# A change to a kernel

A Trainium2 kernel in raw Bass. Each change is traced through the code before it is run; then its result is given, and at the end why.

## The inputs

From the reference program:

~~~python
kernel_name = 'mk_flamingo_gated_d2_seqx_r4_7173f2'
~~~

The reference program's inputs, by name, type and shape:

~~~text
x: float32 [16, 128, 256]
ctx_1024: float32 [16, 128, 256]
mask_Bx1xS2_bk0: bool [16, 1, 128]
g_xattn: float32 [2]
g_ffn: float32 [2]
L0_ffn_Wg: float32 [256, 8]
L0_ffn_W_in: float32 [8, 256, 1024]
L0_ffn_W_out: float32 [8, 512, 256]
L1_xattn_Wq: float32 [256, 256]
L1_xattn_bq: float32 [256]
L1_xattn_Wk: float32 [256, 256]
L1_xattn_bk: float32 [256]
L1_xattn_Wv: float32 [256, 256]
L1_xattn_bv: float32 [256]
L1_ffn_gate_w: float32 [8, 256]
L1_ffn_w1: float32 [8, 256, 1024]
L1_ffn_w2: float32 [8, 1024, 256]
~~~

## The kernel

This version passes the check below. Parts that the changes do not touch are left out, as marked.

~~~python
import math
from contextlib import ExitStack
import numpy as np
import concourse.bass as bass
from concourse import mybir
ALU = mybir.AluOpType
ACT = mybir.ActivationFunctionType
AX = mybir.AxisListType
F32 = mybir.dt.float32
F32R = mybir.dt.float32r
BF16 = mybir.dt.bfloat16
I32 = mybir.dt.int32
U32 = mybir.dt.uint32
U8 = mybir.dt.uint8
P = 128
NB, S, D = 16, 128, 256
T = NB * S
DC = D // P
E, K = 8, 2
QB = 4
NQ = NB // QB
QN = QB * P
NG = K * NB
F0 = 512
F1 = 1024
CAP = math.ceil(K * T / E * 1.25)
CT = CAP // P
TILES0 = E * CT
TILES1 = K * T // P + E - 1
NA = max(TILES0, TILES1 + 1)
HALF = CAP // 2
FB0 = F0 // P
FB1 = F1 // P
PIECES = 4
STEPS0 = 2 * FB0
LN_EPS = 1e-5
NEG = -1.0e30
WIN = DC * 2 * F0
WOUT0 = F0 // P * D
WOUT1 = F1 // P * D
SCALE = 1.0 / math.sqrt(D)
_at, CF = 0, {}
for _n, _w in (("ident", P), ("decay", P), ("causal", P), ("reset", E * NG), ("iota_e", E), ("iota_a", NA),
               ("trash", NA), ("part", 1), ("eps", 1), ("group1", NG),
               ("before", P), ("ones", P), ("iota", P)):
    CF[_n] = (_at, _at + _w)
    _at += _w
CF_W = _at
CB = {"before": (0, P), "ones": (P, 2 * P), "iota": (2 * P, 3 * P)}
def constants():
    f = np.zeros((P, CF_W), np.float32)
    r = np.arange(P)
    def put(name, value):
        f[:, slice(*CF[name])] = value
    put("ident", np.eye(P))
    lag = r[None, :] - r[:, None]
    put("decay", np.where(lag >= 0, np.float64(np.float32(0.9)) ** np.maximum(lag, 0), 0.0))
    put("causal", np.where(r[None, :] <= r[:, None], 0.0, NEG))
    put("reset", np.tile(np.arange(NG) > 0, E)[None, :])
# ... lines 60 to 67 left out
    put("iota", r[None, :])
    return f
def build(nc, x, ctxt, mask, g_xattn, g_ffn, wg0, w_in, w_out, wq, bq, wk, bk, wvT, bv, wg1T, w1, w2, cf_d, out):
    with ExitStack() as ctx:
        def sb(name, shape, dt=F32):
            return ctx.enter_context(nc.sbuf_tensor(name, shape, dt))
        def sem(name):
            return ctx.enter_context(nc.semaphore(name))
        xn_rows = [nc.dram_tensor(f"xn_rows{layer}", [T, D], F32) for layer in (0, 1)]
        y_rows = [nc.dram_tensor(f"y_rows{layer}", [K * T + NA * P, D], F32) for layer in (0, 1)]
# ... lines 78 to 89 left out
        xhi, xlo = (sb(n, [P, DC, CAP], F32R) for n in ("xhi", "xlo"))
        hhi, hlo = (sb(n, [P, FB0 * CAP], F32R) for n in ("hhi", "hlo"))
        bias_at = flat(cx[:, 0:NB // 2, :])
        xg = sb("xg", [P, 2 * CT, D])
# ... lines 94 to 117 left out
        rr = sb("rr", [P, 4, NB])
        xflat = flat(xg[:, :, :])
        oha = xflat[:, 0:NG * NA].rearrange("p (g a) -> p g a", g=NG)
        ring = sb("ring", [P, NG * NA])
        rhs_a = ring[:, :].bitcast(BF16).rearrange("p (g a) -> p g a", g=NG)
        ga = ring[:, 0:4 * HALF].rearrange("p (n c) -> p n c", n=4)
        ohb = flat(ys[:, :, :])[:, 0:NG * P // 2].bitcast(BF16).rearrange("p (g n) -> p g n", g=NG)
        inv = sb("inv", [P, 4, NA])
# ... lines 126 to 133 left out
        def context_at(name, q):
            flat_at = (flat(xT[:, :, :]) if name == "cT again" else flat(ys[:, QB:2 * QB, :])) if q % 2 else \
                raw[:, WIN + WOUT0:WIN + WOUT0 + DC * QN]
            return flat_at.rearrange("p (c n) -> p c n", c=DC)
        wkqT = xflat[:, NG * NA:NG * NA + DC * D].rearrange("p (c d) -> p c d", c=DC)
        bk_wide = xflat[:, NG * NA + DC * D:NG * NA + DC * (D + P)].rearrange("p (c n) -> p c n", c=DC)
        bq_wide, u_wide = (ys[:, 2 * QB + n, :].rearrange("p (c n) -> p c n", c=DC) for n in range(2))
        xn0 = xflat[:, 0:QB * D].rearrange("p (b d) -> p b d", b=QB)
        prb, pT = (xflat[:, QB * D + n * QN:QB * D + (n + 1) * QN].rearrange("p (b s) -> p b s", b=QB)
                   for n in range(2))
        att = sb("att", [P, 2, 4, QB])
        def psum(name):
            return ctx.enter_context(nc.psum_tensor(name, [P, 2, 512], F32))
        PA, PB, PC, PD = psum("PA"), psum("PB"), psum("PC"), psum("PD")
        def c(name):
            return cf[:, CF[name][0]:CF[name][1]]
        ident, decay = c("ident"), c("decay")
        before, ones_b, iota_b = (cb[:, a:b] for a, b in (CB["before"], CB["ones"], CB["iota"]))
        def bank0(par, t):
            return PB[:, (par * CT + t) % 2, 0:D].rearrange("p (c n) -> p c n", c=DC)
        def hid_at(h, s):
            half, fb = divmod(s, FB0)
            return h[:, fb * CAP + half * HALF:fb * CAP + (half + 1) * HALF]
        def yk(layer, q, k):
            if layer == 0:
                rows = ys[:, 0:K * QB, :] if q % 2 else cx[:, NB // 2:NB, :]
                return rows[:, k * QB:(k + 1) * QB, :]
            return cx[:, (2 * (q % 2) + k) * QB:(2 * (q % 2) + k + 1) * QB, :]
        cf_in, cb_ready, g_in, small_in, mask_in = (sem(n) for n in ("cf_in", "cb_ready", "g_in", "small_in", "mask_in"))
        x_in = [sem(f"x_in{q}") for q in range(NQ)]
        ctx_in = [sem(f"ctx_in{q}") for q in range(NQ)]
        zero_ready, zero_out = sem("zero_ready"), sem("zero_out")
        sq_ready, ret_done, ret_used = sem("sq_ready"), sem("ret_done"), sem("ret_used")
        evac_ready, evac_done = sem("evac_ready"), sem("evac_done")
        v_ready = sem("v_ready")
        var_ready, sd_ready = sem("var_ready"), sem("sd_ready")
        coef_ready, xn0_ready, wide_ready, pad_ready = (sem(n) for n in (
            "coef_ready", "xn0_ready", "wide_ready", "pad_ready"))
# ... lines 172 to 178 left out
        win_in, wout_in = [[sem(f"{n}{layer}") for layer in (0, 1)] for n in ("win_in", "wout_in")]
        win_hi, win_lo, wout_hi, wout_lo = [[sem(f"{n}{layer}") for layer in (0, 1)] for n in (
            "win_hi", "win_lo", "wout_hi", "wout_lo")]
        g0_in = [sem(f"g0_in{s}") for s in range(2 * CT)]
        s0_out = [sem(f"s0_out{s}") for s in range(2 * CT)]
        xt0_done, xt0_hi, xt0_lo, hid0_done, gelu_done, hid0_used, h0_hi, h0_lo = (sem(n) for n in (
            "xt0_done", "xt0_hi", "xt0_lo", "hid0_done", "gelu_done", "hid0_used", "h0_hi", "h0_lo"))
        y0_done, y0_evac, ys0_free = sem("y0_done"), sem("y0_evac"), sem("ys0_free")
        y_in = [sem(f"y_in{q}") for q in range(2)]
# ... lines 188 to 200 left out
        for t in range(NQ + 2):
            for n, q in (("cT", t), ("w", t), ("gT", t), ("xT", t - 2)):
                if 0 <= q < NQ and (n != "w" or t == 0):
                    EV1[n, q] = len(EV1) + 1
        for q in range(NQ):
            for n in ("cT again", "v", "bias"):
                EV1[n, q] = len(EV1) + 1
        EV2 = {}
        for t in range(NQ + 3):
# ... lines 210 to 212 left out
        VAR, COEF, XN = {}, {}, {}
# ... lines 214 to 223 left out
        def tiles(dram, row0, n):
            return dram[row0:row0 + n * P, :].rearrange("(b p) d -> p b d", p=P)
        TAB_EXPERT, TAB_SPLIT, TAB_LANDED = range(3)
# ... lines 227 to 230 left out
        def piece_in(n):
            at = (n % 2) * F1 + (n // 2) * 512
            return slice(at, at + 512)
        def piece_out(n):
            return slice(WIN + n * WOUT1 // PIECES, WIN + (n + 1) * WOUT1 // PIECES)
        block = ctx.enter_context(nc.Block())
        @block.sync
        def _(sp):
# ... lines 239 to 255 left out
            def load(layer, wanted, first):
                src, n = ((w_in_v, w_out_v), (w1_v, w2_v))[layer][1 - first], (DC, (FB0, FB1)[layer])[1 - first]
                dst = raw[:, 0:WIN] if first else raw[:, WIN:WIN + (WOUT0, WOUT1)[layer]]
                sp.dma_start(dst.rearrange("p (c f) -> p c f", c=n), src[wanted])\
                    .then_inc((win_in if first else wout_in)[layer], 16)
            load(0, 0, False)
            sp.wait_ge(zero_ready, 1)
# ... lines 263 to 275 left out
            def fetch(layer, q):
                for k in range(K):
                    sp.dma_start(yk(layer, q, k), tiles(y_rows[layer], k * T + q * QN, QB)).then_inc(y_in[q % 2], 16)
            for hi, lo, first in ((win_hi[0], win_lo[0], True), (wout_hi[0], wout_lo[0], False)):
                sp.wait_ge(hi, (DC if first else 1) * E)
                sp.wait_ge(lo, (DC if first else 1) * E)
                load(1, 0, first)
            for s in range(2 * CT):
# ... lines 284 to 315 left out
        def _(pool):
            pool.memset(ys[:, 0:QB, :], 0.0).then_inc(zero_ready, 1)
            for t in range(NQ):
                pool.wait_ge(ctx_in[t], 16)
                if t >= 2:
                    pool.wait_ge(ret_done, t - 1)
                pool.tensor_tensor(cx2[:, t % 2], cx[:, t * QB:(t + 1) * QB, :], cx[:, t * QB:(t + 1) * QB, :],
                                   ALU.mult).then_inc(sq_ready, 1)
                if t == 0:
                    pool.wait_ge(cf_in, 16)
                    pool.wait_ge(small_in, 16 * 8)
                    for n, wide in enumerate((bq_wide, bk_wide)):
                        for k in range(DC):
                            ins = pool.tensor_tensor(wide[:, k, :], c("ones"),
                                                     bqk[:, n, k:k + 1].broadcast_to([P, P]), ALU.mult)
                    ins.then_inc(wide_ready, 1)
            def gather0(e):
                for t in range(CT):
                    s = (e % 2) * CT + t
                    pool.indirect_dma_start(xg[:, s, :], None, xn_rows[0].ap(), bass.IndirectOffsetOnAxis(
                        ap=row_x[:, e * CT + t:e * CT + t + 1], axis=0)).then_inc(g0_in[s], 16)
            def scatter0(e):
                for t in range(CT):
                    s = (e % 2) * CT + t
                    pool.wait_ge(y0_evac, 2 + e * CT + t + 1)
                    pool.indirect_dma_start(y_rows[0].ap(), bass.IndirectOffsetOnAxis(
                        ap=row_y[:, e * CT + t:e * CT + t + 1], axis=0), ys[:, s, :], None).then_inc(s0_out[s], 16)
                    if e >= 1:
                        pool.wait_ge(s0_out[s - CT if s >= CT else s + CT], 16 * ((e + 1) // 2))
                        pool.sem_inc(ys0_free, 1)
            pool.wait_ge(rows_ready, 1)
            for n in range(2):
                pool.wait_ge(xn_out0[n], 16 * NQ // 2)
            pool.wait_ge(zero_out, 16 * K * NQ)
            gather0(0)
            gather0(1)
            pool.wait_ge(small_in, 16 * 8)
            for q in range(NQ):
                pool.wait_ge(evac_done, EV1["v", q])
                v = vv[:, q * QB:(q + 1) * QB, :]
                pool.tensor_tensor(v, v, bvb[:, :].unsqueeze(1).broadcast_to([P, QB, D]), ALU.add)\
                    .then_inc(v_ready, 1)
            for e in range(E):
                if e + 2 < E:
                    pool.wait_ge(xt0_done, (e + 1) * CT)
                    gather0(e + 2)
                scatter0(e)
            def gather1(j):
                pool.indirect_dma_start(xg[:, j % 2, :], None, xn_rows[1].ap(), bass.IndirectOffsetOnAxis(
                    ap=row_x[:, j:j + 1], axis=0)).then_inc(g1_in[j % 2], 16)
            pool.wait_ge(rows_ready, 2)
            pool.wait_ge(xn_out1, 16 * NQ)
            gather1(0)
            gather1(1)
            for j in range(-1, TILES1):
                if j + 3 < TILES1:
                    pool.wait_ge(xt1_done, j + 2)
                    gather1(j + 3)
                if j < 0:
                    continue
                pool.wait_ge(y1_evac, 2 + j + 1)
                pool.indirect_dma_start(y_rows[1].ap(), bass.IndirectOffsetOnAxis(ap=row_y[:, j:j + 1], axis=0),
                                        ys[:, j % 2, :], None).then_inc(s1_out[j % 2], 16)
                if j >= 1:
                    pool.wait_ge(s1_out[(j - 1) % 2], 16 * ((j + 1) // 2))
                    pool.sem_inc(ys1_free, 1)
        @block.scalar
        def _(act):
# ... lines 384 to 386 left out
            def root(n, q):
                act.wait_ge(var_ready, VAR[n, q])
                act.activation(sd[:, n, :], mv[:, n, :, 1], ACT.Sqrt, bias=c("eps")).then_inc(sd_ready, 1)
            def normalise(n, q, dst):
                act.wait_ge(coef_ready, COEF[n, q])
                for b in range(QB):
                    ins = act.activation(dst[:, b, :], xs[:, q * QB + b, :], ACT.Identity,
                                         scale=rstd[:, n, b:b + 1], bias=nmr[:, n, b:b + 1])
                ins.then_inc(xn_ready if n else xn0_ready, 1)
            for t in range(NQ + 2):
                if t < NQ:
                    root(0, t)
                    act.wait_ge(evac_ready, EV1["cT", t])
                    act.activation(context_at("cT", t), PB[:, :, :], ACT.Copy).then_inc(evac_done, 1)
                if t == 0:
                    act.wait_ge(evac_ready, EV1["w", 0])
                    act.activation(wkqT, PC[:, :, 0:D], ACT.Copy)
                    act.activation(u_wide, PD[:, 1, 0:DC * P].rearrange("p (c n) -> p c n", c=DC), ACT.Copy)
                    act.activation(c("causal"), PD[:, 1, DC * P:DC * P + P], ACT.Copy)
                    act.activation(gbias[:, :], PD[:, 1, DC * P + P:DC * P + P + DC], ACT.Copy)\
                        .then_inc(evac_done, 1)
                if t >= 2:
# ... lines 409 to 419 left out
                if t >= 2:
                    act.wait_ge(evac_ready, EV1["xT", t - 2])
                    act.activation(xT[:, :, :], PB[:, :, :], ACT.Copy).then_inc(evac_done, 1)
                if 0 <= t - 1 < NQ:
                    root(1, t - 1)
            for q in range(NQ):
                act.wait_ge(evac_ready, EV1["cT again", q])
                act.activation(context_at("cT again", q), PB[:, :, :], ACT.Copy).then_inc(evac_done, 1)
                if q == 0:
                    act.wait_ge(e_arg, 1)
                    act.activation(pr[:, :, :], lg[:, :, :], ACT.Exp).then_inc(e_ready, 1)
                act.wait_ge(evac_ready, EV1["v", q])
                act.activation(flat(vv[:, q * QB:(q + 1) * QB, :]), flat(PC[:, :, :]), ACT.Copy)\
                    .then_inc(evac_done, 1)
                act.wait_ge(evac_ready, EV1["bias", q])
                act.activation(bias_at[:, q * QN:(q + 1) * QN], PA[:, q % 2, :], ACT.Copy).then_inc(evac_done, 1)
            def win0(e, k):
                act.wait_ge(win_in[0], e * 16 + 16)
                act.activation(whi[:, k * 2 * F0:(k + 1) * 2 * F0], raw[:, k * 2 * F0:(k + 1) * 2 * F0], ACT.Copy)\
                    .then_inc(win_hi[0], 1)
            def wout0(e):
                act.wait_ge(wout_in[0], e * 16 + 16)
                act.activation(whi[:, WIN:WIN + WOUT0], raw[:, WIN:WIN + WOUT0], ACT.Copy).then_inc(wout_hi[0], 1)
            def xt0(par, e):
                for t in range(CT):
                    act.wait_ge(xt0_done, e * CT + t + 1)
                    act.activation(xhi[:, :, t * P:(t + 1) * P], bank0(par, t), ACT.Copy).then_inc(xt0_hi, 1)
            def hid0(e, first=False):
                for s in range(STEPS0 + 1):
                    if s < STEPS0:
                        act.wait_ge(hid0_done, e * STEPS0 + s + 1)
                        act.wait_ge(h0_lo, e * STEPS0 + s + 1)
                        act.activation(ga[:, s % 4, :], (PA, PC)[s % 2][:, 0, 0:HALF], ACT.Gelu)\
                            .then_inc(gelu_done, 1)
                    if s >= 1:
                        act.wait_ge(hid0_used, e * STEPS0 + s + 2)
                        act.activation(hid_at(hhi, s - 1), ga[:, (s - 1) % 4, :], ACT.Copy).then_inc(h0_hi, 1)
                    if s == 1 and not first:
                        wout0(e)
            def out0(par, e, last=False):
                for t in range(CT):
                    if t < DC and not last:
                        win0(e + 1, t)
                    act.wait_ge(y0_done, e * CT + t + 1)
                    act.wait_ge(ys0_free, e * CT + t + 1)
                    act.activation(ys[:, par * CT + t, :], PD[:, (par * CT + t) % 2, 0:D], ACT.Copy)\
                        .then_inc(y0_evac, 1)
            act.sem_inc(y0_evac, 2)
            for k in range(DC):
                win0(0, k)
            wout0(0)
            xt0(0, 0)
            hid0(0, first=True)
            xt0(1, 1)
            out0(0, 0)
            with act.Fori(0, E // 2 - 1) as i:
                for par in (1, 0):
                    e = i * 2 + 2 - par
                    hid0(e)
                    xt0(1 - par, e + 1)
                    out0(par, e)
            hid0(E - 1)
            out0(1, E - 1, last=True)
            def split1(arrived, count, done, pieces):
                act.wait_ge(arrived, count)
                for n in range(PIECES):
                    act.activation(whi[:, pieces(n)], raw[:, pieces(n)], ACT.Copy).then_inc(done, 1)
            act.wait_ge(y0_done, TILES0)
            split1(win_in[1], 16, win_hi[1], piece_in)
            split1(wout_in[1], 16, wout_hi[1], piece_out)
            for t in range(NQ + 3):
                if t >= 3:
                    if t >= 4:
                        act.wait_ge(xn_out1, 16 * (t - 3))
                    normalise(3, t - 3, xn[:, 1])
                if t < NQ:
                    root(2, t)
                if t >= 3:
                    act.wait_ge(evac2_ready, EV2["xT3", t - 3])
                    act.activation(xT[:, :, :], PB[:, :, :], ACT.Copy).then_inc(evac2_done, 1)
                if 0 <= t - 1 < NQ:
                    q = t - 1
# ... lines 502 to 511 left out
                if 0 <= t - 1 < NQ:
                    act.wait_ge(evac2_ready, EV2["pT", t - 1])
                    act.activation(pT[:, :, :], PA[:, 1, :].rearrange("p (b s) -> p b s", b=QB), ACT.Copy)\
                        .then_inc(evac2_done, 1)
                if t < NQ:
                    act.wait_ge(evac2_ready, EV2["xT2", t])
                    act.activation(xT[:, :, :], PB[:, :, :], ACT.Copy).then_inc(evac2_done, 1)
                if 0 <= t - 2 < NQ:
                    root(3, t - 2)
            act.wait_ge(e_arg, 2)
            act.activation(rr[:, 1, :], rr[:, 0, :], ACT.Exp).then_inc(e_ready, 1)
            def landed(j):
                return act.value_load(tabi[0:1, TAB_LANDED, bass.ds(j, 1)], min_val=0, max_val=16 * (E + 1))
            def win1(j, count):
                with act.If(count > 0):
                    act.wait_ge(hid1_done, j * 2 + 1)
                    split1(win_in[1], count, win_hi[1], piece_in)
                with act.Else():
                    act.drain().then_inc(win_hi[1], PIECES)
            def wout1(j, count):
                with act.If(count > 0):
                    act.wait_ge(y1_done, j + 1)
                    split1(wout_in[1], count, wout_hi[1], piece_out)
                with act.Else():
                    act.drain().then_inc(wout_hi[1], PIECES)
            def xt1(par, j):
                act.wait_ge(xt1_done, j + 1)
                act.activation(xhi[:, par, 0:D], PB[:, par, 0:D], ACT.Copy).then_inc(xt1_hi, 1)
            def silu1(j):
                for f in range(2):
                    act.wait_ge(hid1_done, j * 2 + f + 2)
                    act.activation(h1[:, f * 512:(f + 1) * 512], PA[:, f, :], ACT.Silu).then_inc(silu_done, 1)
            def turn1(j):
                for n in range(2):
                    act.wait_ge(ht1_done, j * 2 + n + 1)
                    act.activation(hhi[:, n * 512:(n + 1) * 512], PC[:, n, :], ACT.Copy).then_inc(ht1_hi, 1)
            def step(par, j, more=2):
                of_j = landed(j)
                of_next = landed(j + 2) if more == 2 else None
                turn1(j)
                wout1(j, of_j)
                if more >= 1:
                    silu1(j + 1)
                if more >= 2:
                    win1(j + 2, of_next)
                    xt1(par, j + 2)
# ... lines 558 to 571 left out
        def _(dve):
            links = [0]
            def link(ins):
                links[0] += 1
                ins.then_inc(chain, 1)
                dve.wait_ge(chain, links[0])
            def norm_stats(n, q):
                for b in range(QB):
                    ins = dve.bn_stats(stats[:, b, :], xs[:, q * QB + b, :])
                link(ins)
                for b in range(QB):
                    ins = dve.bn_aggr(mv[:, n, b, :], stats[:, b, :])
                link(ins)
                dve.sem_inc(var_ready, 1)
            def coefs(n, q):
                dve.wait_ge(sd_ready, VAR[n, q])
                link(dve.reciprocal(rstd[:, n, :], sd[:, n, :]))
                link(dve.scalar_tensor_tensor(nmr[:, n, :], mv[:, n, :, 0], -1.0, rstd[:, n, :], ALU.mult, ALU.mult))
                dve.sem_inc(coef_ready, 1)
# ... lines 591 to 609 left out
            link(dve.tensor_copy(cb[:, :], cf[:, CF["before"][0]:CF["iota"][1]]))
            dve.sem_inc(cb_ready, 1)
            def best_two(src):
                for b in range(NB):
                    ins = dve.max(top[:, b, :], src[:, b, :])
                link(ins)
                for b in range(NB):
                    ins = dve.max_index(topi[:, b, :], top[:, b, :], src[:, b, :])
                link(ins)
                link(dve.tensor_copy(eidx[:, :].rearrange("p (k b) -> p k b", k=K),
                                     topi[:, :, 0:K].rearrange("p b k -> p k b")))
                link(dve.tensor_tensor(oh[:, :, :], eidx[:, :].unsqueeze(1).broadcast_to([P, E, NG]),
                                       c("iota_e").unsqueeze(2).broadcast_to([P, E, NG]), ALU.is_equal))
                dve.sem_inc(oh_ready, 1)
            def ranks(layer):
                dve.wait_ge(rank_done, layer + 1)
                totals = PD[:, 1, E * NG:2 * E * NG]
                link(dve.tensor_tensor_scan(flat(incl[:, :, :]), c("reset"), totals, 0.0, ALU.mult, ALU.add))
                link(dve.tensor_tensor(flat(loc[:, :, :]), flat(incl[:, :, :]), totals, ALU.subtract))
                link(dve.tensor_tensor(flat(loc[:, :, :]), flat(loc[:, :, :]), PD[:, 1, 0:E * NG], ALU.add))
            def pick(dst):
                link(dve.tensor_tensor(flat(loc[:, :, :]), flat(loc[:, :, :]), flat(oh[:, :, :]), ALU.mult))
                link(dve.tensor_reduce(dst, loc[:, :, :].rearrange("p e g -> p g e"), AX.X, ALU.add))
            def invert(layer, slot):
# ... lines 634 to 651 left out
                link(dve.scalar_tensor_tensor(inv[:, 2, :], inv[:, 1, :], float(-P), c("trash"), ALU.add,
                                              ALU.subtract))
                link(dve.scalar_tensor_tensor(inv[:, 3, :], inv[:, 0, :], 1.0, inv[:, 2, :], ALU.min, ALU.mult))
                link(dve.tensor_tensor(row_y[:, :], inv[:, 3, :], c("trash"), ALU.add))
                link(dve.tensor_scalar(row_x[:, :], row_y[:, :], T - 1, None, ALU.bitwise_and))
                dve.sem_inc(rows_ready, 1)
            def over_e(ap):
                return ap.unsqueeze(2).broadcast_to([P, NB, E])
            dve.wait_ge(lg_done, 1)
            logits = PD[:, 0, 0:NB * E].rearrange("p (b e) -> p b e", e=E)
            link(dve.tensor_reduce(rr[:, 0, :], logits, AX.X, ALU.max))
            link(dve.tensor_tensor(lg[:, :, :], logits, over_e(rr[:, 0, :]), ALU.subtract))
            dve.sem_inc(e_arg, 1)
            dve.wait_ge(e_ready, 1)
            link(dve.tensor_reduce(rr[:, 2, :], pr[:, :, :], AX.X, ALU.add))
# ... lines 667 to 686 left out
                                        ALU.mult)
            link(ins)
            dve.wait_ge(mask_in, 16)
            for q in range(NQ):
                dve.wait_ge(evac_done, EV1["bias", q])
                at = bias_at[:, q * QN:(q + 1) * QN]
                ins = dve.scalar_tensor_tensor(at, mask8[:, q * QN:(q + 1) * QN], NEG, at, ALU.mult, ALU.add)
            ins.then_inc(pad_ready, 1)
            def win0(e, k):
                dve.wait_ge(win_hi[0], e * DC + k + 1)
                at = slice(k * 2 * F0, (k + 1) * 2 * F0)
                dve.tensor_tensor(wlo[:, at], raw[:, at], whi[:, at].bitcast(F32), ALU.subtract)\
                    .then_inc(win_lo[0], 1)
            def wout0(e):
                dve.wait_ge(wout_hi[0], e + 1)
                at = slice(WIN, WIN + WOUT0)
                dve.tensor_tensor(wlo[:, at], raw[:, at], whi[:, at].bitcast(F32), ALU.subtract)\
                    .then_inc(wout_lo[0], 1)
            def xt0(par, e):
                for t in range(CT):
                    dve.wait_ge(xt0_hi, e * CT + t + 1)
                    at = xlo[:, :, t * P:(t + 1) * P]
                    dve.tensor_tensor(at, bank0(par, t), xhi[:, :, t * P:(t + 1) * P].bitcast(F32), ALU.subtract)\
                        .then_inc(xt0_lo, 1)
            def hid0(e, first=False):
                for s in range(STEPS0 + 1):
                    if s < STEPS0:
                        dve.wait_ge(gelu_done, e * STEPS0 + s + 1)
                        dve.tensor_tensor(ga[:, s % 4, :], ga[:, s % 4, :], (PA, PC)[s % 2][:, 1, 0:HALF],
                                          ALU.mult).then_inc(hid0_used, 1)
                    if s >= 1:
                        dve.wait_ge(h0_hi, e * STEPS0 + s)
                        dve.tensor_tensor(hid_at(hlo, s - 1), ga[:, (s - 1) % 4, :],
                                          hid_at(hhi, s - 1).bitcast(F32), ALU.subtract).then_inc(h0_lo, 1)
                    if s == 2 and not first:
                        wout0(e)
            def out0(e):
                for k in range(DC):
                    win0(e + 1, k)
            dve.sem_inc(xt0_lo, 2)
            dve.sem_inc(hid0_used, 2)
            dve.sem_inc(h0_lo, 4)
            dve.sem_inc(ys0_free, 2 * CT)
            for k in range(DC):
                win0(0, k)
            wout0(0)
            xt0(0, 0)
            hid0(0, first=True)
            xt0(1, 1)
            out0(0)
            with dve.Fori(0, E // 2 - 1) as i:
                for par in (1, 0):
                    e = i * 2 + 2 - par
                    hid0(e)
                    xt0(1 - par, e + 1)
                    out0(e)
            hid0(E - 1)
            def low(dst, src, hi):
                return dve.tensor_tensor(dst, src, hi.bitcast(F32), ALU.subtract)
            def split1(before_it, hi_done, done, pieces):
                for n in range(PIECES):
                    dve.wait_ge(hi_done, before_it + n + 1)
                    low(wlo[:, pieces(n)], raw[:, pieces(n)], whi[:, pieces(n)]).then_inc(done, 1)
            def combine(layer, q):
                dve.wait_ge(y_in[q % 2], 32 * (2 * layer + q // 2 + 1))
                for k in range(K):
                    for b in range(QB):
                        n = q * QB + b
                        ins = dve.scalar_tensor_tensor(xs[:, n, :], yk(layer, q, k)[:, b, :],
                                                       gates[layer][:, k * NB + n:k * NB + n + 1], xs[:, n, :],
                                                       ALU.mult, ALU.add)
                    link(ins)
                dve.sem_inc(yk_used, 1)
            split1(0, win_hi[1], win_lo[1], piece_in)
            split1(0, wout_hi[1], wout_lo[1], piece_out)
            for t in range(NQ + 3):
                if t < NQ:
# ... lines 764 to 768 left out
                if 0 <= t - 1 < NQ:
# ... lines 770 to 773 left out
                    link(dve.tensor_scalar(att[:, q % 2, 1, :], att[:, q % 2, 0, :], -SCALE, None, ALU.mult))
                    dve.sem_inc(sc_ready, 1)
                if t < NQ:
                    coefs(2, t)
                if 0 <= t - 2 < NQ:
# ... lines 779 to 787 left out
                    link(ins)
                    dve.sem_inc(pv_used, 1)
                    norm_stats(3, q)
            dve.wait_ge(lg_done, 2)
# ... lines 792 to 797 left out
            link(dve.tensor_tensor_scan(te[:, 1, :], c("ones")[:, 0:E], te[:, 0, :], 0.0, ALU.mult, ALU.add))
            link(dve.tensor_tensor(te[:, 2, :], te[:, 1, :], te[:, 0, :], ALU.subtract))
            link(dve.tensor_scalar(te[:, 3, :], te[:, 2, :], float(P), None, ALU.mult))
            link(dve.tensor_tensor(loc[:, :, :], loc[:, :, :], te[:, 3, :].unsqueeze(2).broadcast_to([P, E, NG]),
# ... lines 802 to 828 left out
            def landed(j):
                return dve.value_load(tabi[0:1, TAB_LANDED, bass.ds(j, 1)], min_val=0, max_val=16 * (E + 1))
            def win1(j, new):
                with dve.If(new > 0):
                    split1(j * PIECES + PIECES, win_hi[1], win_lo[1], piece_in)
                with dve.Else():
                    dve.drain().then_inc(win_lo[1], PIECES)
            def wout1(j, new):
                with dve.If(new > 0):
                    split1(j * PIECES + PIECES, wout_hi[1], wout_lo[1], piece_out)
                with dve.Else():
                    dve.drain().then_inc(wout_lo[1], PIECES)
            def xt1(par, j):
                dve.wait_ge(xt1_hi, j + 1)
                low(xlo[:, par, 0:D], PB[:, par, 0:D], xhi[:, par, 0:D]).then_inc(xt1_lo, 1)
            def evac1(par, j):
                dve.wait_ge(y1_done, j + 2)
                dve.wait_ge(ys1_free, j + 1)
                dve.tensor_copy(ys[:, par, :], PD[:, par, 0:D]).then_inc(y1_evac, 1)
            def step(par, j, more=True, last=True):
                of_j = landed(j)
                of_next = landed(j + 2) if more else None
                if last:
                    evac1(1 - par, j - 1)
                for n in range(2):
                    dve.wait_ge(ht1_hi, j * 2 + n + 1)
                    at = slice(n * 512, (n + 1) * 512)
                    low(hlo[:, at], PC[:, n, :], hhi[:, at]).then_inc(ht1_lo, 1)
                wout1(j, of_j)
                if more:
# ... lines 859 to 879 left out
        def _(pe):
            def turn(src):
                for k in range(DC):
                    for b in range(QB):
                        mm = pe.transpose(PB[:, k, b * P:(b + 1) * P], src[:, b, k * P:(k + 1) * P], ident)
                return mm
            def product(dst, lhs, rhs):
                for k, (a, b) in enumerate(zip(lhs, rhs)):
                    mm = pe.matmul(dst, a, b, start=(k == 0), stop=(k == len(lhs) - 1))
                return mm
            def router(layer, q):
                for b in range(QB):
                    mm = product(PD[:, 0, (q * QB + b) * E:(q * QB + b + 1) * E],
                                 [xT[:, k, b * P:(b + 1) * P] for k in range(DC)],
                                 [wg[:, layer, k, :] for k in range(DC)])
                if q == NQ - 1:
                    mm.then_inc(lg_done, 1)
            pe.wait_ge(cf_in, 16)
            def retention(q):
                pe.wait_ge(sq_ready, q + 1)
                if q >= 1:
                    pe.wait_ge(ret_used, q)
                for n in range(2):
                    mm = pe.matmul(PA[:, n, :], decay, flat(cx2[:, q % 2, 2 * n:2 * n + 2, :]), start=True, stop=True)
                mm.then_inc(ret_done, 1)
# ... lines 905 to 919 left out
            def context(n, q):
                pe.wait_ge(ctx_in[q], 16)
                if EV1[n, q] > 1:
                    pe.wait_ge(evac_done, EV1[n, q] - 1)
                turn(cx[:, q * QB:(q + 1) * QB, :]).then_inc(evac_ready, 1)
            def keys(q):
                pe.wait_ge(evac_done, max(EV1["cT", q], EV1["w", 0]))
                cT = context_at("cT", q)
                for m in range(DC):
                    mm = product(PC[:, m, :], [wkqT[:, k, m * P:(m + 1) * P] for k in range(DC)],
                                 [cT[:, k, :] for k in range(DC)])
                mm.then_inc(evac_ready, 1)
            def values(q):
# ... lines 933 to 939 left out
                if q == 0:
                    pe.wait_ge(ret_used, NQ)
                product(PA[:, q % 2, :], [u_wide[:, k, :] for k in range(DC)] + [ident],
                        [cT[:, k, :] for k in range(DC)] +
                        [c("causal").unsqueeze(1).broadcast_to([P, QB, S])]).then_inc(evac_ready, 1)
# ... lines 945 to 960 left out
            def ranks(layer):
                pe.wait_ge(oh_ready, layer + 1)
                pe.matmul(PD[:, 1, 0:E * NG], before, flat(oh[:, :, :]), start=True, stop=True)
                pe.matmul(PD[:, 1, E * NG:2 * E * NG], ones_b, flat(oh[:, :, :]), start=True, stop=True)\
                    .then_inc(rank_done, 1)
            def invert(layer):
                pe.wait_ge(map_ready, layer + 1)
                for g in range(NG):
                    mm = pe.matmul(PD[:, 0, 128:128 + 2 * NA], ohb[:, g, :], rhs_a[:, g, :], start=(g == 0),
                                   stop=(g == NG - 1))
                mm.then_inc(map_done, 1)
            context("cT again", 0)
            values(0)
            pe.wait_ge(cb_ready, 1)
            ranks(0)
            for q in range(1, NQ):
                if q == NQ - 1:
                    invert(0)
                context("cT again", q)
                values(q)
            def exact(dst, lhs_hi, lhs_lo, rhs_hi, rhs_lo, first=True, last=True):
                n = len(lhs_hi)
                for k in range(n):
                    for a, b in ((lhs_hi, rhs_hi), (lhs_hi, rhs_lo), (lhs_lo, rhs_hi)):
                        mm = pe.matmul(dst, a[k], b[k], start=(first and k == 0 and a is lhs_hi and b is rhs_hi),
                                       stop=(last and k == n - 1 and a is lhs_lo))
                return mm
            def xt0(i, par, e):
                for t in range(CT):
                    s = par * CT + t
                    pe.wait_ge(g0_in[s], i * 16 + 16)
                    pe.wait_ge(xt0_lo, e * CT + t + 1)
                    for k in range(DC):
                        mm = pe.transpose(PB[:, s % 2, k * P:(k + 1) * P], xg[:, s, k * P:(k + 1) * P], ident)
                    mm.then_inc(xt0_done, 1)
            def hid0(i, par, e):
                pe.wait_ge(win_lo[0], e * DC + DC)
                pe.wait_ge(xt0_lo, e * CT + CT + 2)
                for s in range(STEPS0):
                    half, fb = divmod(s, FB0)
                    pe.wait_ge(hid0_used, e * STEPS0 + s + 1)
                    for n in range(2):
                        col = n * F0 + fb * P
                        mm = exact((PA, PC)[s % 2][:, n, 0:HALF],
                                   *([w[:, col + k * 2 * F0:col + k * 2 * F0 + P] for k in range(DC)]
                                     for w in (whi, wlo)),
                                   *([v[:, k, half * HALF:(half + 1) * HALF] for k in range(DC)] for v in (xhi, xlo)))
                    mm.then_inc(hid0_done, 1)
            def out0(i, par, e):
                pe.wait_ge(wout_lo[0], e + 1)
                pe.wait_ge(h0_lo, e * STEPS0 + STEPS0 + 4)
                for t in range(CT):
                    pe.wait_ge(y0_evac, e * CT + t + 1)
                    exact(PD[:, (par * CT + t) % 2, 0:D],
                          *([h[:, f * CAP + t * P:f * CAP + (t + 1) * P] for f in range(FB0)] for h in (hhi, hlo)),
                          *([w[:, WIN + f * D:WIN + (f + 1) * D] for f in range(FB0)] for w in (whi, wlo)))\
                        .then_inc(y0_done, 1)
            pe.wait_ge(evac_done, len(EV1))
            xt0(0, 0, 0)
            with pe.Fori(0, E // 2 - 1) as i:
                for par in range(2):
                    e = i * 2 + par
                    hid0(i, par, e)
                    xt0(i + par, 1 - par, e + 1)
                    out0(i, par, e)
            i = E // 2 - 1
            hid0(i, 0, E - 2)
            xt0(i, 1, E - 1)
            out0(i, 0, E - 2)
            hid0(i, 1, E - 1)
            out0(i, 1, E - 1)
            pe.wait_ge(v_ready, NQ)
            pe.wait_ge(pad_ready, 1)
            for t in range(NQ + 3):
                if t >= 3:
                    q = t - 3
                    pe.wait_ge(xn_ready, XN[3, q])
                    pe.wait_ge(evac2_done, EV2["xT3", q] - 1)
                    turn(xn[:, 1]).then_inc(evac2_ready, 1)
                    pe.wait_ge(evac2_done, EV2["xT3", q])
                    router(1, q)
                if 0 <= t - 1 < NQ:
                    q = t - 1
                    pe.wait_ge(exp_done, q + 1)
                    pe.wait_ge(evac2_done, EV2["pT", q] - 1)
                    for b in range(QB):
                        mm = pe.transpose(PA[:, 1, b * S:(b + 1) * S], prb[:, b, :], ident)
                    mm.then_inc(evac2_ready, 1)
                if t < NQ:
                    pe.wait_ge(xn_ready, XN[2, t])
                    if EV2["xT2", t] > 1:
                        pe.wait_ge(evac2_done, EV2["xT2", t] - (2 if t >= 1 else 1))
                    turn(xn[:, 0]).then_inc(evac2_ready, 1)
                if 0 <= t - 1 < NQ:
# ... lines 1055 to 1058 left out
                    for b in range(QB):
                        mm = pe.matmul(PC[:, b // 2, (b % 2) * D:(b % 2 + 1) * D], pT[:, b, :], vv[:, q * QB + b, :],
                                       start=True, stop=True)
                    mm.then_inc(pv_done, 1)
                if t < NQ:
# ... lines 1064 to 1066 left out
                    for b in range(QB):
                        n = (t * QB + b) * S
                        mm = product(PA[:, 0, b * S:(b + 1) * S],
                                     [xT[:, k, b * P:(b + 1) * P] for k in range(DC)] + [ident],
                                     [gT[:, k, n:n + S] for k in range(DC)] + [bias_at[:, n:n + S]])
                    mm.then_inc(sc_done, 1)
            ranks(1)
            invert(1)
            def xt1(i, par, j):
                pe.wait_ge(g1_in[par], i * 16 + 16)
                pe.wait_ge(xt1_lo, j + 1)
                for k in range(DC):
                    mm = pe.transpose(PB[:, par, k * P:(k + 1) * P], xg[:, par, k * P:(k + 1) * P], ident)
                mm.then_inc(xt1_done, 1)
            def hid1(par, j):
                pe.wait_ge(xt1_lo, j + 3)
                for f in range(2):
                    pe.wait_ge(win_lo[1], (j + 1) * PIECES + 2 * f + 2)
                    pe.wait_ge(silu_done, j * 2 + f + 1)
                    exact(PA[:, f, :], *([v[:, par, k * P:(k + 1) * P] for k in range(DC)] for v in (xhi, xlo)),
                          *([w[:, k * F1 + f * 512:k * F1 + (f + 1) * 512] for k in range(DC)] for w in (whi, wlo)))\
                        .then_inc(hid1_done, 1)
            def turn1(j):
                for n in range(2):
                    pe.wait_ge(silu_done, j * 2 + n + 3)
                    pe.wait_ge(ht1_lo, j * 2 + n + 1)
                    for b in range(4):
                        f = n * 4 + b
                        mm = pe.transpose(PC[:, n, b * P:(b + 1) * P], h1[:, f * P:(f + 1) * P], ident)
                    mm.then_inc(ht1_done, 1)
            def out1(par, j):
                pe.wait_ge(ht1_lo, j * 2 + 4)
                pe.wait_ge(y1_evac, j + 1)
                per = FB1 // PIECES
                for n in range(PIECES):
                    pe.wait_ge(wout_lo[1], (j + 1) * PIECES + n + 1)
                    mm = exact(PD[:, par, 0:D], *([h[:, f * P:(f + 1) * P] for f in range(n * per, (n + 1) * per)]
                                                  for h in (hhi, hlo)),
                               *([w[:, WIN + f * D:WIN + (f + 1) * D] for f in range(n * per, (n + 1) * per)]
                                 for w in (whi, wlo)), first=n == 0, last=n == PIECES - 1)
                mm.then_inc(y1_done, 1)
# ... lines 1108 to 1126 left out
def flat(ap):
    return ap.rearrange("p a b -> p (a b)")
def kernel(**inputs):
# ... lines 1130 to 1133 left out
    def give(name, a):
        a = np.ascontiguousarray(a)
        arrays[name] = a
        args.append(nc.dram_tensor(name, a.shape, mybir.dt.from_np(a.dtype), kind="ExternalInput").ap())
# ... lines 1138 to 1148 left out
    out = nc.dram_tensor("out", (NB, S, D), F32, kind="ExternalOutput").ap()
# ... lines 1150 to 1153 left out
~~~

## The check

Each version is built for the chip and then run in the instruction-level simulator with its race detector on. The run must end, and the outputs must be finite and agree with the reference within bounds. A version can fail by a data race, a semaphore race, a deadlock, NaN or inf, wrong values, a read of memory that it has not written, or a refusal by the build. The simulator fills memory that was never written with NaN and refuses most reads of bytes that still belong to an earlier tile. The race detector takes semaphore waits and drains, with what follows from them, as order. Queue order serves between TensorE's matmuls and transposes, except in the row-tile case below; on another engine it does not order a compute instruction's write after an earlier compute instruction's read, whatever the distance. It also counts as data races, when nothing orders them, two engines on one PSUM bank and 32-partition quadrant, reads included; two matmuls from different row tiles of one tiling mode into one bank and quadrant; and two Pool instructions in which different Q7 cores both read or both write the same 16 partitions, the cores being counted from each operand's start partition. A wait on an engine's compute instruction covers its earlier compute instructions. Most reads of SBUF or PSUM bytes last written under another tensor's name are refused, padding included.

## Change 1, to the kernel above

~~~diff
--- before.py
+++ after.py
@@ -149,8 +149,8 @@
             return cf[:, CF[name][0]:CF[name][1]]
         ident, decay = c("ident"), c("decay")
         before, ones_b, iota_b = (cb[:, a:b] for a, b in (CB["before"], CB["ones"], CB["iota"]))
-        def bank0(par, t):
-            return PB[:, (par * CT + t) % 2, 0:D].rearrange("p (c n) -> p c n", c=DC)
+        def bank0(t):
+            return PB[:, t // 2 % 2, (t % 2) * D:(t % 2 + 1) * D].rearrange("p (c n) -> p c n", c=DC)
         def hid_at(h, s):
             half, fb = divmod(s, FB0)
             return h[:, fb * CAP + half * HALF:fb * CAP + (half + 1) * HALF]
@@ -440,10 +440,10 @@
             def wout0(e):
                 act.wait_ge(wout_in[0], e * 16 + 16)
                 act.activation(whi[:, WIN:WIN + WOUT0], raw[:, WIN:WIN + WOUT0], ACT.Copy).then_inc(wout_hi[0], 1)
-            def xt0(par, e):
-                for t in range(CT):
+            def xt0(e, tiles_now):
+                for t in tiles_now:
                     act.wait_ge(xt0_done, e * CT + t + 1)
-                    act.activation(xhi[:, :, t * P:(t + 1) * P], bank0(par, t), ACT.Copy).then_inc(xt0_hi, 1)
+                    act.activation(xhi[:, :, t * P:(t + 1) * P], bank0(t), ACT.Copy).then_inc(xt0_hi, 1)
             def hid0(e, first=False):
                 for s in range(STEPS0 + 1):
                     if s < STEPS0:
@@ -456,30 +456,35 @@
                         act.activation(hid_at(hhi, s - 1), ga[:, (s - 1) % 4, :], ACT.Copy).then_inc(h0_hi, 1)
                     if s == 1 and not first:
                         wout0(e)
-            def out0(par, e, last=False):
-                for t in range(CT):
-                    if t < DC and not last:
-                        win0(e + 1, t)
+            def evac0(par, e, tiles_now):
+                for t in tiles_now:
                     act.wait_ge(y0_done, e * CT + t + 1)
                     act.wait_ge(ys0_free, e * CT + t + 1)
                     act.activation(ys[:, par * CT + t, :], PD[:, (par * CT + t) % 2, 0:D], ACT.Copy)\
                         .then_inc(y0_evac, 1)
+            def out0(par, e):
+                evac0(par, e, [0])
+                win0(e + 1, 0)
+                xt0(e + 1, range(4))
+                evac0(par, e, [1])
+                win0(e + 1, 1)
+                evac0(par, e, [2])
+                xt0(e + 1, [4])
+                evac0(par, e, range(3, CT))
             act.sem_inc(y0_evac, 2)
             for k in range(DC):
                 win0(0, k)
             wout0(0)
-            xt0(0, 0)
+            xt0(0, range(CT))
             hid0(0, first=True)
-            xt0(1, 1)
             out0(0, 0)
             with act.Fori(0, E // 2 - 1) as i:
                 for par in (1, 0):
                     e = i * 2 + 2 - par
                     hid0(e)
-                    xt0(1 - par, e + 1)
                     out0(par, e)
             hid0(E - 1)
-            out0(1, E - 1, last=True)
+            evac0(1, E - 1, range(CT))
             def split1(arrived, count, done, pieces):
                 act.wait_ge(arrived, count)
                 for n in range(PIECES):
@@ -702,11 +707,11 @@
                 at = slice(WIN, WIN + WOUT0)
                 dve.tensor_tensor(wlo[:, at], raw[:, at], whi[:, at].bitcast(F32), ALU.subtract)\
                     .then_inc(wout_lo[0], 1)
-            def xt0(par, e):
-                for t in range(CT):
+            def xt0(e, tiles_now):
+                for t in tiles_now:
                     dve.wait_ge(xt0_hi, e * CT + t + 1)
                     at = xlo[:, :, t * P:(t + 1) * P]
-                    dve.tensor_tensor(at, bank0(par, t), xhi[:, :, t * P:(t + 1) * P].bitcast(F32), ALU.subtract)\
+                    dve.tensor_tensor(at, bank0(t), xhi[:, :, t * P:(t + 1) * P].bitcast(F32), ALU.subtract)\
                         .then_inc(xt0_lo, 1)
             def hid0(e, first=False):
                 for s in range(STEPS0 + 1):
@@ -721,25 +726,22 @@
                     if s == 2 and not first:
                         wout0(e)
             def out0(e):
-                for k in range(DC):
-                    win0(e + 1, k)
-            dve.sem_inc(xt0_lo, 2)
+                win0(e + 1, 0)
+                xt0(e + 1, range(4))
+                win0(e + 1, 1)
+                xt0(e + 1, [4])
             dve.sem_inc(hid0_used, 2)
             dve.sem_inc(h0_lo, 4)
             dve.sem_inc(ys0_free, 2 * CT)
             for k in range(DC):
                 win0(0, k)
             wout0(0)
-            xt0(0, 0)
+            xt0(0, range(CT))
             hid0(0, first=True)
-            xt0(1, 1)
             out0(0)
-            with dve.Fori(0, E // 2 - 1) as i:
-                for par in (1, 0):
-                    e = i * 2 + 2 - par
-                    hid0(e)
-                    xt0(1 - par, e + 1)
-                    out0(e)
+            with dve.Fori(0, E - 2) as i:
+                hid0(i + 1)
+                out0(i + 1)
             hid0(E - 1)
             def low(dst, src, hi):
                 return dve.tensor_tensor(dst, src, hi.bitcast(F32), ALU.subtract)
@@ -985,17 +987,18 @@
                         mm = pe.matmul(dst, a[k], b[k], start=(first and k == 0 and a is lhs_hi and b is rhs_hi),
                                        stop=(last and k == n - 1 and a is lhs_lo))
                 return mm
-            def xt0(i, par, e):
-                for t in range(CT):
+            def xt0(i, par, e, tiles_now):
+                for t in tiles_now:
                     s = par * CT + t
                     pe.wait_ge(g0_in[s], i * 16 + 16)
-                    pe.wait_ge(xt0_lo, e * CT + t + 1)
+                    if t == 4:
+                        pe.wait_ge(xt0_lo, e * CT + 2)
                     for k in range(DC):
-                        mm = pe.transpose(PB[:, s % 2, k * P:(k + 1) * P], xg[:, s, k * P:(k + 1) * P], ident)
+                        mm = pe.transpose(bank0(t)[:, k, :], xg[:, s, k * P:(k + 1) * P], ident)
                     mm.then_inc(xt0_done, 1)
             def hid0(i, par, e):
                 pe.wait_ge(win_lo[0], e * DC + DC)
-                pe.wait_ge(xt0_lo, e * CT + CT + 2)
+                pe.wait_ge(xt0_lo, e * CT + CT)
                 for s in range(STEPS0):
                     half, fb = divmod(s, FB0)
                     pe.wait_ge(hid0_used, e * STEPS0 + s + 1)
@@ -1006,29 +1009,31 @@
                                      for w in (whi, wlo)),
                                    *([v[:, k, half * HALF:(half + 1) * HALF] for k in range(DC)] for v in (xhi, xlo)))
                     mm.then_inc(hid0_done, 1)
-            def out0(i, par, e):
-                pe.wait_ge(wout_lo[0], e + 1)
-                pe.wait_ge(h0_lo, e * STEPS0 + STEPS0 + 4)
-                for t in range(CT):
+            def out0(par, e, tiles_now):
+                for t in tiles_now:
+                    pe.wait_ge(wout_lo[0], e + 1)
+                    steps = FB0 if (t + 1) * P <= HALF else STEPS0
+                    pe.wait_ge(h0_lo, e * STEPS0 + steps + 4)
                     pe.wait_ge(y0_evac, e * CT + t + 1)
                     exact(PD[:, (par * CT + t) % 2, 0:D],
                           *([h[:, f * CAP + t * P:f * CAP + (t + 1) * P] for f in range(FB0)] for h in (hhi, hlo)),
                           *([w[:, WIN + f * D:WIN + (f + 1) * D] for f in range(FB0)] for w in (whi, wlo)))\
                         .then_inc(y0_done, 1)
+            def expert0(i, par, e):
+                hid0(i, par, e)
+                out0(par, e, [0])
+                xt0(i + par, 1 - par, e + 1, range(4))
+                out0(par, e, [1, 2])
+                xt0(i + par, 1 - par, e + 1, [4])
+                out0(par, e, range(3, CT))
             pe.wait_ge(evac_done, len(EV1))
-            xt0(0, 0, 0)
+            xt0(0, 0, 0, range(CT))
             with pe.Fori(0, E // 2 - 1) as i:
                 for par in range(2):
-                    e = i * 2 + par
-                    hid0(i, par, e)
-                    xt0(i + par, 1 - par, e + 1)
-                    out0(i, par, e)
-            i = E // 2 - 1
-            hid0(i, 0, E - 2)
-            xt0(i, 1, E - 1)
-            out0(i, 0, E - 2)
-            hid0(i, 1, E - 1)
-            out0(i, 1, E - 1)
+                    expert0(i, par, i * 2 + par)
+            expert0(E // 2 - 1, 0, E - 2)
+            hid0(E // 2 - 1, 1, E - 1)
+            out0(1, E - 1, range(CT))
             pe.wait_ge(v_ready, NQ)
             pe.wait_ge(pad_ready, 1)
             for t in range(NQ + 3):
~~~

### Trace

1. The diff, in order.
 - `bank0(t)`: tile t now sits in `PB[:, t // 2 % 2, (t % 2) * D : ...]`, two tiles per PSUM bank. Before, tiles alternated banks by `(par * CT + t) % 2`.
 - ACT `xt0(e, tiles_now)`: takes a tile list and reads `bank0(t)`, writes `xhi`, increments `xt0_hi`.
 - ACT `out0`: split into `evac0` pieces with `win0(e + 1, k)` and `xt0(e + 1, ...)` between; the start, loop and end follow.
 - DVE `xt0`, `out0`: the same regrouping; `dve.sem_inc(xt0_lo, 2)` removed; the loop becomes `Fori(0, E - 2)` over e = 1..6.
 - PE `xt0`: the per-tile wait on `xt0_lo` is replaced by one wait at t == 4; output goes to `bank0(t)[:, k, :]`.
 - PE `hid0`: `xt0_lo` threshold drops by 2.
 - PE `out0`: `wout_lo`, `h0_lo` waits move inside the loop; `h0_lo` needs only `FB0` steps for early tiles.
 - PE `expert0`: new interleave, and a new tail.

2. Constants: T = 2048, CAP = ceil(2·2048/8·1.25) = 640, CT = 5, HALF = 320, FB0 = 4, STEPS0 = 8, D = 256, DC = 2. `PB` is [P, 2, 512] fp32, so each index of the middle dimension is 2 KiB, one bank. The new map is t=0: bank 0 columns 0-255; t=1: bank 0 columns 256-511; t=2: bank 1 columns 0-255; t=3: bank 1 columns 256-511; t=4: bank 0 columns 0-255. Bytes stay in range; the view [P, 2, 128] gives each transpose a legal 128-column fp32 output.

3. Byte reuse: does t=4 overwrite t=0 too early? PE waits `pe.wait_ge(xt0_lo, e * CT + 2)` there. With the base of 2 gone, that means DVE has finished tiles 0 and 1 of expert e, and each DVE subtraction followed ACT's `xt0_hi`. Both readers of bank 0 are finished before t=4. Across experts, `hid0` of e waits for `xt0_lo >= e * CT + CT`, so all five tiles are read before `xt0` of e+1 starts. Reuse of bytes is closed.

4. Bank sharing: is anything holding PE off bank 0 while t=0 is read? First call, `xt0(0, 0, 0, range(CT))`:
 - PE, t=0: waits `g0_in[0] >= 16`, transposes into bank 0 columns 0-255, `xt0_done` becomes 1.
 - PE, t=1: waits only `g0_in[1] >= 16`; `if t == 4` is false. It transposes into bank 0 columns 256-511.
 - ACT, t=0: `act.wait_ge(xt0_done, 0 * CT + 0 + 1)`, so it needs 1, then reads bank 0 columns 0-255 over all 128 partitions.
 Nothing makes PE's t=1 wait for ACT's read, and ACT does not wait for 2. `g0_in[1]` comes from the Pool gather, issued before any of this, and has no edge from ACT. The two accesses are on one bank and all four quadrants, unordered. The Trainium skill's PSUM page says that a TensorE write and a ScalarE read in one bank and quadrant collide even at disjoint columns, and the check counts it as a race.

5. The same pair further on. PE's t=1 is also unordered with DVE's `tensor_tensor(at, bank0(0), ...)`, since DVE waits `xt0_hi >= 1` only. Between ACT and DVE, ACT's t=1 needs `xt0_done >= 2` and reads bank 0 while DVE may still read t=0 in bank 0; no wait of ACT on `xt0_lo` exists. Read against read counts as well. Tiles 2 and 3 in bank 1 repeat it. In the old version, PE's t=1 went to bank 1, and t=2 waited `xt0_lo >= e * CT + 3`, with base 2 meaning DVE's t=0 was finished; that removed wait was the one that kept each bank to one engine at a time.

6. Middle trip, e = 3 while preparing expert 4: PE runs `out0` of tile 0, then `xt0` tiles 0..3 back to back with only `g0_in` waits. ACT reaches `xt0(4, range(4))` after `evac0` tile 0 and `win0(4, 0)`, and waits `xt0_done >= 21` for tile 0. If ACT is late, PE may have all four tiles finished in time, but no semaphore says so; the race is still unordered. The last preparation, for e = 7, has the same shape.

7. Could a cycle stop the run sooner? The first preparation needs nothing from later: ACT and DVE run `xt0(0, range(CT))` after `wout0(0)`, and PE's t=4 needs `xt0_lo >= 2`, which DVE gives after tiles 0 and 1. For expert 0's output: PE does out tile 0, four transposes, out tiles 1 and 2, transpose 4, out tiles 3 and 4. ACT does evac 0, win 0, xt 0..3, evac 1, win 1, evac 2, xt 4, evac 3 and 4. PE's out t needs `y0_evac >= t + 1` with base 2, so tile 2 needs evac 0 only; tiles 3 and 4 need evac 1 and 2. DVE does win 0, xt 0..3, win 1, xt 4, following ACT. Pool gathers e+2 only after `xt0_done >= (e + 1) * CT`, and gather0(e+1) was issued one trip earlier, ahead of scatter0(e-1). No cycle shows. The loader's weight waits are partly left out.

8. Early `xhi` and weight overwrites: is `xhi` overwritten by expert e+1 while `hid0` of e reads it? ACT's `evac0(par, e, [0])` waits `y0_done >= e * CT + 1`, and PE's output follows all eight hidden steps in its in-order matmul stream. `win0(e + 1, 0)` writes `whi` after the same wait. DVE reaches `xlo` and `wlo` after `win_hi`, hence after the same event. Closed.

9. Shortened `h0_lo` wait: tiles 0 and 1 read hidden columns 0-255, within half 0 (0-319), written by steps 0..3. `e * 8 + 4 + 4` with base 4 is exactly four steps. Tile 2 covers 256-383 and takes the full threshold. `wout_lo >= e + 1` is still waited for. Closed.

10. Counts: DVE does expert 0, then e = 1..6, then `hid0(E - 1)`; ACT covers the same. Increments of `xt0_lo` reach 5 per expert, total 40, matching the final `hid0` threshold of 7·5 + 5 = 40. No count is off.

11. Weighing. Byte reuse, counts, overwrites and progress close. The packing of two tiles into one bank is left without any order between PE's transpose of the odd tile and the reads of the even one, and between ACT and DVE in that bank. It is met at the first expert's first two tiles, before any other new ordering matters, and no schedule adds the missing edge. The forecast is a data race, a PSUM bank conflict in `PB` bank 0, reported at the first `xt0`.

Verdict before the run: it fails with a data race (chance of passing: 4 in 100).

### Result

The version failed with a data race.

~~~text
PsumBankConflict: PSUM bank conflict (core 0): Activation READ(PB) and the earlier PE WRITE(PB) both use PSUM bank 2, partitions 0-31, and nothing orders them: the earlier instruction is PE instruction #249 and engine Activation is only synchronized with PE instructions through #247.
Prior Instruction I-3672 :  PE Matmult out=[dt.float32@PB_set+384:[[1024, 128], [1, 128]]] in=[dt.float32@cf_set:[[1146, 128], [1, 128]], dt.float32@xg_set+384:[[2560, 128], [1, 128]]] start_tensor_calc=True stop_tensor_calc=True is_transpose=True tile_size=(128, 128) tile_position=(0, 0)  update:S[xt0_done]++1
Current Instruction I-1160 : ACT Activation wait:S[xt0_done]>=1 out=[dt.float32r@xhi_set:[[1280, 128], [640, 2], [1, 128]]] in=[dt.float32@PB_set:[[1024, 128], [1, 256]], 0, 1, 0] func=ActivationFunctionType.Copy  update:S[xt0_hi]++1
~~~

## Trying a fix

Steps 4 and 5 found this. Activation I-1160 is tile 0's read after `xt0_done>=1`; PE I-3672, at PB+384, is tile 1's second transpose in bank 2, which is `PB` index 0. The repair must order both PE against the reads and ACT against DVE, in each pair.

~~~diff
--- before.py
+++ after.py
@@ -443,5 +443,7 @@
             def xt0(e, tiles_now):
                 for t in tiles_now:
-                    act.wait_ge(xt0_done, e * CT + t + 1)
+                    act.wait_ge(xt0_done, e * CT + min(t - t % 2 + 2, CT))
+                    if t % 2 == 1:
+                        act.wait_ge(xt0_lo, e * CT + t)
                     act.activation(xhi[:, :, t * P:(t + 1) * P], bank0(t), ACT.Copy).then_inc(xt0_hi, 1)
             def hid0(e, first=False):
~~~

ACT now waits for 2, 2, 4, 4, 5 transposed tiles, and DVE follows through `xt0_hi`. Each odd tile's ACT read also waits for DVE's even one. PE's tile 4 already waits for both readers of tiles 0 and 1. No cycle shows: tiles 0 to 3 need no reader, and DVE's even read needs only ACT's earlier copy. The remaining risk is a second fault in the new interleave or in the left-out loader waits. Chance of passing: 88 in 100.

The patched version passed the check.

The pass bears out the added order. The patch cures the fault: ACT reads after both tiles of a bank are written, and its odd read follows DVE's even one. The two edits ran together, so neither is proven alone, and the patched version was not run on a chip. It gives up ACT's even copy beside PE's odd transposes and its odd copy beside DVE's even subtraction; the interleave stays. No further place shows.

## Why change 1 failed

The deciding rule is in the check and in the Trainium skill's PSUM page: two engines on one bank and quadrant conflict, even at disjoint columns, reads included. Before the change, neighbouring tiles alternated banks, and `pe.wait_ge(xt0_lo, e * CT + t + 1)` held PE off a bank until both readers had left it.

A chip can be harmed too: by that page an overlap raises `PSUM_COLLISION` and the colliding reads mostly get wrong data. The failing version on a chip: not run.

The trace in hindsight. Steps 4 and 5 decided it; step 4 named the pair that the message prints.

One false count, in step 7: "four transposes". `xt0` over `range(4)` issues eight `pe.transpose`, two per tile; the wait order it describes is unaffected.

Step 5's second fault, ACT's read of tile 1 beside DVE's read of tile 0, is not named by the message. The patched version orders it with the wait on `xt0_lo`, which no run tested alone.

The patched version keeps the interleave and the shortened `h0_lo` wait, so its pass agrees with steps 7 to 9. Step 7's loader waits rested partly on left-out lines.

To carry over. When a change packs two tiles into one PSUM bank, check that waits order every access by one engine to one tile against every access by another engine to its neighbour in the same quadrant, since disjoint columns do not separate them. Between the producer and a reader, either order serves: the reader may wait until both tiles are written, or the producer may wait for the readers of the first before it writes the second.
